# A change to a kernel

A Trainium2 kernel in raw Bass. Each change is traced through the code before it is run; then its result is given, and at the end why.

## The inputs

From the reference program:

~~~python
kernel_name = 'mk_early_fusion_d1_tok_img1024_r4_aae693'
~~~

The reference program's inputs, by name, type and shape:

~~~text
x: float32 [64, 3, 96, 96]
txt: float32 [64, 77, 256]
L0_tok_W: float32 [256, 768]
L0_tok_b: float32 [256]
L0_tok_cls_token: float32 [1, 1, 256]
L0_tok_pos_enc: float32 [1, 37, 256]
L0_attn_W_in: float32 [256, 1024]
L0_attn_conv_w: float32 [512, 4]
L0_attn_conv_b: float32 [512]
L0_attn_W_x: float32 [512, 48]
L0_attn_W_dt: float32 [16, 512]
L0_attn_b_dt: float32 [512]
L0_attn_A_log: float32 [512, 16]
L0_attn_D: float32 [512]
L0_attn_W_out: float32 [512, 256]
L0_ffn_index_b: int32 [512]
L0_ffn_index_t: int32 [512]
L0_ffn_sw1: float32 [128, 256]
L0_ffn_sb1: float32 [128]
L0_ffn_sw2: float32 [128, 256]
L0_ffn_sb2: float32 [128]
L0_ffn_sw3: float32 [256, 128]
L0_ffn_sb3: float32 [256]
L0_ffn_s_ln_g: float32 [128]
L0_ffn_s_ln_b: float32 [128]
L0_ffn_sg_w: float32 [1, 256]
L0_ffn_sg_b: float32 [1]
L0_ffn_eg_w: float32 [8, 256]
L0_ffn_eg_b: float32 [8]
L0_ffn_exp_bias: float32 [8]
L0_ffn_ew1: float32 [8, 128, 256]
L0_ffn_eb1: float32 [8, 128]
L0_ffn_ew2: float32 [8, 128, 256]
L0_ffn_eb2: float32 [8, 128]
L0_ffn_ew3: float32 [8, 256, 128]
L0_ffn_eb3: float32 [8, 256]
L0_ffn_sel_ln_g: float32 [128]
L0_ffn_sel_ln_b: float32 [128]
~~~

## The kernel

This version passes the check below. Parts that the changes do not touch are left out, as marked.

~~~python
from contextlib import ExitStack
import concourse.bass as bass
from concourse import mybir
ALU = mybir.AluOpType
ACT = mybir.ActivationFunctionType
AX = mybir.AxisListType
F32 = mybir.dt.float32
I32 = mybir.dt.int32
P = 128
EPS = 1e-5
BIG = 1e30
A_TOP = -1e-26
ON_POOL = (1, 3, 8, 10, 12, 14)
def fusion_kernel(nc, x_patches, txt_t, tok_w, tok_b, cls_t, pos_t, w_in, conv_w, conv_b, w_x, w_dt, b_dt,
                  a_log, d_skip, w_out, index_b, index_t, sw1, sb1, sw2, sb2, sw3, sb3, s_ln_g, s_ln_b,
                  gate_w, sg_b, eg_b, exp_bias, ew1, eb1, ew2, eb2, ew3, eb3, sel_ln_g, sel_ln_b, out):
    GROUPS, _, FK, IMG2 = x_patches.shape
    SEQ = 2
    IMG = IMG2 // SEQ
    TXT = txt_t.shape[-1]
    T = 1 + IMG + TXT
    TOK = SEQ * T
    DM = out.shape[2]
    DC = DM // P
    DI = d_skip.shape[0] * d_skip.shape[1]
    CH = DI // P
    NQ = 4
    DQ = P // NQ
    J = P // DQ
    NI = a_log.shape[3]
    NS = NQ * NI
    UNITS = CH * NI
    UNIT = J * TOK
    TAPS = conv_w.shape[2]
    PAD = TAPS - 1
    R = w_dt.shape[0]
    H = sw3.shape[0]
    BATCH = GROUPS * SEQ
    ROWS = BATCH * T
    XRING, SLOTS, HRING = 8, 2, 5
    LEAD = 4
    M = index_b.shape[0] * index_b.shape[1]
    MT = M // P
    E = gate_w.shape[2] - 1
    ON_DVE = tuple(k for k in range(UNITS) if k not in ON_POOL)
    N_DVE, N_POOL = len(ON_DVE), len(ON_POOL)
    bc_scratch = nc.dram_tensor("bc_scratch", (2, 2 * NS, TOK), F32, kind="Internal").ap()
    u_scratch = nc.dram_tensor("u_scratch", (2, 2, J, DQ, 2 * TOK), F32, kind="Internal").ap()
    delta_scratch = nc.dram_tensor("delta_scratch", (2, 2, J, DQ, 2 * TOK), F32, kind="Internal").ap()
    h2_scratch = nc.dram_tensor("h2_scratch", (ROWS, DM), F32, kind="Internal").ap()
    h2_groups = h2_scratch.rearrange("(g s t) d -> g t s d", s=SEQ, t=T)
    out_groups = out.rearrange("(g s) t d -> g t s d", s=SEQ)
    out_rows = out.rearrange("b t d -> (b t) d")
    with ExitStack() as whole:
        def sem(name):
            return whole.enter_context(nc.semaphore(name))
        def sb_in(stack, name, shape, dt=F32):
            return stack.enter_context(nc.sbuf_tensor(name, shape, dt))
        psum = whole.enter_context(nc.psum_tensor("psum", [P, 8, 512], F32))
        raw = sb_in(whole, "raw", [P, 2, MT], I32)
        pos_f = sb_in(whole, "pos_f", [P, 2, MT])
        tmp_f = sb_in(whole, "tmp_f", [P, 2, MT])
        ok_f = sb_in(whole, "ok_f", [P, 2, MT])
        row_f = sb_in(whole, "row_f", [P, MT])
        to_f = sb_in(whole, "to_f", [P, MT])
        row_i = sb_in(whole, "row_i", [P, MT], I32)
        to_i = sb_in(whole, "to_i", [P, MT], I32)
        idx_in = sem("idx_in")
        idx_step = sem("idx_step")
        IDX_STEPS = 15
        with ExitStack() as ctx:
# ... lines 72 to 77 left out
            win = sb("win", [P, DC, 2 * DI])
            cw = sb("cw", [P, CH, TAPS])
            cb = sb("cb", [P, CH])
            conv_d = sb("conv_d", [P, CH, TAPS, P])
            wx = sb("wx", [P, CH, 2 * NS + R])
            wdt = sb("wdt", [64, DI])
            a_neg = sb("a_neg", [P, CH, J, NI])
            dsk = sb("dsk", [P, CH])
            skip_w = sb("skip_w", [P, CH, P])
            wout = sb("wout", [P, CH, DM])
# ... lines 88 to 103 left out
            xh = sb("xh", [P, 2, DC, TOK])
# ... lines 105 to 107 left out
            xi = sb("xi", [P, CH, SEQ, PAD + T])
            soft = sb("soft", [P, CH, TOK])
            xs = sb("xs", [P, 2, CH, TOK])
            sz = sb("sz", [P, 2, CH, TOK])
            dbl = sb("dbl", [64, TOK])
            delta = sb("delta", [P, CH, TOK])
            u = sb("u", [P, CH, TOK])
# ... lines 115 to 119 left out
            y = sb("y", [P, 2, CH, TOK])
# ... lines 121 to 169 left out
            at = in_u[:, 0:2 * E * H].rearrange("p (m e h) -> p m e h", m=2, e=E)
# ... lines 171 to 180 left out
            YB, AB, BB, CB = 4, 5, 6, 7
            def slot(k):
                lo = (k % SLOTS) * 1024
                return flat[:, lo:lo + UNIT]
# ... lines 185 to 191 left out
            def gate_of(g):
                return {GROUPS - 2: sq[:, 0], GROUPS - 1: xh[:, 0, 0]}.get(g, gate[:])
            def vv_of(g):
                return {GROUPS - 2: sq[:, 1], GROUPS - 1: xh[:, 0, 1]}.get(g, vv[:])
            def ffn_free(e, g):
                if g == GROUPS - 2:
                    e.wait_ge(var_mm, GROUPS)
                elif g == GROUPS - 1:
                    e.wait_ge(z_mm, 2 * GROUPS)
# ... lines 201 to 219 left out
            def z_bank(half):
                return pair((AB, CB)[half])
# ... lines 222 to 269 left out
                  (xb[:], exp_bias.partition_broadcast(P)), (selg[:], sel_ln_g), (selb[:], sel_ln_b)]
            GW_IN = 16 * len(GW)
            EW = [(e1[:], ew1), (e2[:], ew2), (e3[:], ew3)]
            EW_IN = 16 * len(EW)
            EB = [(eb1b, eb1.partition_broadcast(P)), (eb2b, eb2.partition_broadcast(P)), (eb3r, eb3)]
            EB_IN = 16 * len(EB)
            GATE_STEPS = 17
            xp_in = sem("xp_in")
            txt_in = sem("txt_in")
            tok_mm = sem("tok_mm")
            img_done = sem("img_done")
            cent_mm = sem("cent_mm")
            cent_done = sem("cent_done")
            sq_done = sem("sq_done")
            var_mm = sem("var_mm")
            lnv_done = sem("lnv_done")
            rstd_done = sem("rstd_done")
            xh_done = sem("xh_done")
            xi_mm = sem("xi_mm")
            xi_ev = sem("xi_ev")
            conv_mm = sem("conv_mm")
            xs_done = sem("xs_done")
            z_mm = sem("z_mm")
            sz_done = sem("sz_done")
            dbl_mm = sem("dbl_mm")
            dbl_ev = sem("dbl_ev")
            bc_out = sem("bc_out")
            b_in = sem("b_in")
            c_in = sem("c_in")
            delta_in = (sem("delta_in_lo"), sem("delta_in_hi"))
            u_in = (sem("u_in_lo"), sem("u_in_hi"))
            dt_mm = sem("dt_mm")
            abs_done = sem("abs_done")
            spe_done = sem("spe_done")
            spl_done = sem("spl_done")
            delta_done = sem("delta_done")
            u_out_s = (sem("u_out_lo"), sem("u_out_hi"))
            delta_out_s = (sem("delta_out_lo"), sem("delta_out_hi"))
            u_done = sem("u_done")
            exp_done = sem("exp_done")
            dbu_done = sem("dbu_done")
            scan_done = sem("scan_done")
            c_dve = sem("c_dve")
            c_pool = sem("c_pool")
            red_mm = sem("red_mm")
            y_done = sem("y_done")
# ... lines 316 to 341 left out
            conv_loads = [(win[:], w_in), (cw[:], conv_w), (cb[:], conv_b)]
# ... lines 343 to 353 left out
            DVE_TOKENS = 3 + 2 * DC
            DVE_CONV = DVE_TOKENS + CH * TAPS
            CONST_DVE = DVE_CONV + 8 + CH
            def need(e, semaphore, value):
                if not isinstance(value, int) or value > 0:
                    e.wait_ge(semaphore, value)
            def runs(g):
                return not isinstance(g, int) or 0 <= g < GROUPS
            def over_steps(e, body, first=None, ready=None, later=None, last=None):
                for i in range(-2, GROUPS + 1):
                    if i == -2 and first is not None:
                        first()
                    else:
                        body(i)
                    if i == -1 and ready is not None:
                        ready()
                    if i == 1 and later is not None:
                        later()
                    if i == GROUPS - 1 and last is not None:
                        last()
            def product_done(e, i, k):
                if k in ON_POOL:
                    e.wait_ge(c_pool, N_POOL * i + ON_POOL.index(k) + 1)
                else:
                    e.wait_ge(c_dve, N_DVE * i + ON_DVE.index(k) + 1)
            with nc.Block() as block:
                @block.sync
                def _(sp):
                    def load_patches(g):
                        sp.dma_start(xp[:, :, g % 2], x_patches[g]).then_inc(xp_in, 16)
                    def load_text(g):
                        for s in range(SEQ):
                            sp.dma_start(h0[:, g % HRING, :, s * T + 1 + IMG:(s + 1) * T], txt_t[g, :, :, s]).then_inc(txt_in, 16)
                    def keep_u(g, half):
                        need(sp, u_in[half], 16 * NQ * (g - 1))
                        rows = u_scratch[g % 2, half].rearrange("j d x -> (j d) x")
                        sp.dma_start(rows, u[:, 2 * half:2 * half + 2].rearrange("p c t -> p (c t)")).then_inc(u_out_s[half], 16)
                    def keep_delta(g, half):
                        need(sp, delta_in[half], 16 * NQ * (g - 1))
                        rows = delta_scratch[g % 2, half].rearrange("j d (z t) -> (j d) z t", t=T)
                        sp.dma_start(rows[:, :, 1:],
                                     delta[:, 2 * half:2 * half + 2].rearrange("p c (s t) -> p (c s) t", s=SEQ)[:, :, 1:]
                                     ).then_inc(delta_out_s[half], 16)
                    def spread(rows, dst, half, done):
                        for q in range(NQ):
                            sp.dma_start(dst[q * DQ:(q + 1) * DQ, half].rearrange("p j c t -> p j (c t)"),
                                         rows.rearrange("j d x -> d j x")).then_inc(done[half], 16)
                    def half_free(g, half):
                        need(sp, dbu_done, UNITS * (g - 1) + UNITS // 2 * (half + 1))
                        need(sp, exp_done, UNITS * (g - 1) + UNITS // 2 * (half + 1))
# ... lines 404 to 441 left out
                    def body(i):
# ... lines 443 to 467 left out
                        if runs(i - 3):
                            need(sp, out_out, 16 * (i - 2))
                        if runs(i + 3):
                            need(sp, h2_mm, i - 1)
# ... lines 472 to 511 left out
                def _(pe):
                    def project(p, bank, at):
                        for c in range(2):
                            for k in range(DC):
                                mm = pe.matmul(bank[:, c], win[:, k, at + c * P:at + (c + 1) * P], xh[:, p, k],
                                               start=(k == 0), stop=(k == DC - 1))
                        return mm
                    def bank_c(g):
                        need(pe, xs_done, 2 * g)
                        need(pe, sz_done, 2 * (g - 1))
                    def tokens(g, count):
                        pe.wait_ge(xp_in, 16 * (g + count))
                        bank_c(g)
                        for c in range(DC):
                            for k in range(FK):
                                mm = pe.matmul(tok_ps[:, c, g % 2:g % 2 + count].rearrange("p h t -> p (h t)"), tokw[:, k, c * P:(c + 1) * P],
                                               xp[:, k, g % 2:g % 2 + count].rearrange("p h t -> p (h t)"),
                                               start=(k == 0), stop=(k == FK - 1))
                        mm.then_inc(tok_mm, count)
                    def center(g):
                        pe.wait_ge(img_done, g + 1)
                        pe.wait_ge(txt_in, 16 * SEQ * (g + 1))
                        for c in range(DC):
                            for k in range(DC):
                                mm = pe.matmul(pair(CB)[:, c], (cent_d if c == k else neg_mean)[:], h0[:, g % HRING, k],
                                               start=(k == 0), stop=(k == DC - 1))
                        mm.then_inc(cent_mm, 1)
                    def var(g):
                        pe.wait_ge(sq_done, g + 1)
                        for k in range(DC):
                            mm = pe.matmul(var_ps, mean_w[:], sq[:, k], start=(k == 0), stop=(k == DC - 1))
                        mm.then_inc(var_mm, 1)
                    def proj_x(g, p, half):
                        if half == 0:
                            pe.wait_ge(xh_done, g + 1)
                        elif runs(g - 4):
                            pe.wait_ge(x2t_ev, g - 3)
                        else:
                            need(pe, delta_done, 2 * g)
                        project(p, x_bank(half), 2 * half * P).then_inc(xi_mm, 1)
                    def convolve(g, half):
                        pe.wait_ge(xi_ev, 2 * g + 1 + half)
                        for c in range(2):
                            at = 2 * half + c
                            for t in range(TAPS):
                                mm = pe.matmul(conv_bank(half)[:, c].rearrange("p (s t) -> p s t", s=SEQ), conv_d[:, at, t],
                                               xi[:, at, :, t:t + T], start=(t == 0), stop=(t == TAPS - 1))
                        mm.then_inc(conv_mm, 1)
                    def proj_z(g, p, half):
                        if half == 1 and runs(g + 1):
                            pe.wait_ge(xs_done, 2 * g + 3)
                        elif half == 1:
                            pe.wait_ge(sz_done, 2 * g)
                        elif runs(g - 3):
                            pe.wait_ge(v_done, g - 2)
                        elif runs(g - 2):
                            pe.wait_ge(h2_ev, g - 1)
                        else:
                            pe.wait_ge(delta_done, 2 * g + 1)
                        project(p, z_bank(half), (CH + 2 * half) * P).then_inc(z_mm, 1)
                    def proj_bcdt(g, p):
                        if isinstance(g, int) and g == 0:
                            pe.wait_ge(const_in, CONST_IN)
                        pe.wait_ge(xs_done, 2 * g + 2)
                        for c in range(CH):
                            mm = pe.matmul(dbl_ps, wx[:, c], xs[:, p, c], start=(c == 0), stop=(c == CH - 1))
                        mm.then_inc(dbl_mm, 1)
                    def proj_delta(g):
                        pe.wait_ge(dbl_ev, g + 1)
                        if runs(g - 4):
                            pe.wait_ge(o_done, g - 3)
                        else:
                            need(pe, sz_done, 2 * g - 1)
                        for half in range(2):
                            for c in range(2):
                                mm = pe.matmul(dt_bank(half)[:, c], wdt[32:33 + R, (2 * half + c) * P:(2 * half + c + 1) * P],
                                               dbl[32:33 + R, :], start=True, stop=True)
                            mm.then_inc(dt_mm, 1)
                    def reduce_states(i, k):
                        c, n = k // NI, k % NI
                        y_ps = pair(YB)[:, c % 2]
                        if k % (2 * NI) == 0:
                            need(pe, y_done, CH // 2 * i + c // 2)
# ... lines 595 to 597 left out
                        for j in range(J):
                            mm = pe.matmul(y_ps[j * DQ:(j + 1) * DQ], fold[:], xr[:, k % XRING, j],
                                           start=False, stop=(n == NI - 1))
                        mm.then_inc(red_mm, 1)
                    def out_proj(g):
                        pe.wait_ge(y_done, CH // 2 * (g + 1))
# ... lines 604 to 609 left out
                        for s in range(SEQ):
                            for k in range(DC):
                                pe.matmul(h2_ps[:, s, k * P:(k + 1) * P], h0[:, g % HRING, k, s * T:(s + 1) * T], ident[:],
                                          start=(k == 0), stop=False)
                            for c in range(CH):
                                mm = pe.matmul(h2_ps[:, s], y[:, g % 2, c, s * T:(s + 1) * T], wout[:, c],
                                               start=False, stop=(c == CH - 1))
                        mm.then_inc(h2_mm, 1)
                    def h2_turn(g):
                        pe.wait_ge(h2n_done, g + 1)
                        if runs(g + 3):
                            pe.wait_ge(delta_done, 2 * g + 8)
                        else:
                            pe.wait_ge(x2t_ev, g)
                        for k in range(DC):
                            for s in range(SEQ):
                                mm = pe.transpose(x2t_ps[:, k, s], h2n[0:T, s, k * P:(k + 1) * P], ident[0:T, 0:T])
                        mm.then_inc(x2t_mm, 1)
                    def ffn_in(g):
                        pe.wait_ge(x2t_ev, g + 1)
                        if g < GROUPS - 2:
                            pe.wait_ge(h2_ev, g + 2)
                        else:
                            pe.wait_ge(scan_done, UNITS * GROUPS)
                            pe.wait_ge(c_dve, N_DVE * GROUPS)
                        for a in range(2):
                            for k in range(DC):
                                mm = pe.matmul(f12_ps(g)[:, a], w12[:, k, a * H:(a + 1) * H], x2t[:, k].rearrange("p s t -> p (s t)"),
                                               start=(k == 0), stop=(k == DC - 1))
                        mm.then_inc(f12_mm, 1)
                    def v_center(g):
                        pe.wait_ge(v_done, g + 1)
                        if runs(g + 3):
                            pe.wait_ge(sz_done, 2 * g + 7)
                        elif g == GROUPS - 3:
                            pe.wait_ge(h2_ev, GROUPS)
                        pe.matmul(vc_ps(g), cent_h[:], vv_of(g), start=True, stop=True).then_inc(vc_mm, 1)
                    def v_var(g):
                        pe.wait_ge(vsq_done, g + 1)
                        pe.matmul(vvar_ps(g), mean_w[:], vsq[:], start=True, stop=True).then_inc(vvar_mm, 1)
                    def ffn_out(g):
                        if not isinstance(g, int) or g == 0:
                            pe.wait_ge(bias_in, 16 * 2 * SEQ)
                        elif g == GROUPS - 1:
                            pe.wait_ge(bias_in, 16 * 3 * SEQ)
                        pe.wait_ge(vn_done, g + 1)
                        for s in range(SEQ):
                            pe.matmul(f3_ps(g)[:, s], plus[0:T + 1], h2_of(g)[0:T + 1, s], start=True, stop=False)
                            mm = pe.matmul(f3_ps(g)[:, s], vv_of(g)[:, s * T:(s + 1) * T], w3[:], start=False, stop=True)
                        mm.then_inc(f3_mm, 1)
                    def bias_rows():
                        pe.wait_ge(ew_in, EW_IN)
                        pe.wait_ge(pool_c, 4)
                        pe.wait_ge(sz_done, 2 * GROUPS)
                        for x in range(E):
                            mm = pe.matmul(psum[0:E, CB, 0:DM], selb_e[:, x], e3[:, x], start=(x == 0), stop=(x == E - 1))
                        mm.then_inc(eb3_mm, 1)
# ... lines 667 to 686 left out
                    def body(i):
# ... lines 688 to 692 left out
                        for k in range(UNITS):
# ... lines 694 to 759 left out
                    over_steps(pe, body, first)
                    ga, gz = GROUPS - 2, GROUPS - 1
                    def turn_rows(m):
                        pe.wait_ge(xm_done, m + 1)
                        if m >= 1:
                            pe.wait_ge(xmt_ev, m)
                        for k in range(DC):
                            mm = pe.transpose(psum[:, YB, k * P:(k + 1) * P], xm[:, m, k * P:(k + 1) * P], ident[:])
                        mm.then_inc(xmt_mm, 1)
                    def gates(m):
                        pe.wait_ge(xmt_ev, m + 1)
                        if m == 0:
                            pe.wait_ge(eb3_done, 1)
                        for k in range(DC):
                            mm = pe.matmul(psum[:, CB, m * (1 + E):(m + 1) * (1 + E)], xmt[:, k, m], gw[:, k],
                                           start=(k == 0), stop=(k == DC - 1))
                        mm.then_inc(gate_mm, 1)
                    def hidden(m, j):
                        if m >= 1:
                            pe.wait_ge(a_done, 2 * m - 1 + j)
                        elif j == 0:
                            pe.wait_ge(scan_done, UNITS * GROUPS)
                            pe.wait_ge(c_dve, N_DVE * GROUPS)
                        else:
                            pe.wait_ge(o_done, GROUPS)
                        for half in range(2):
                            for k in range(DC):
                                mm = pe.matmul(psum[:, 2 * j + half, :], xmt[:, k, m],
                                               (e1, e2)[j][:, k, half * 512:(half + 1) * 512],
                                               start=(k == 0), stop=(k == DC - 1))
                        mm.then_inc(h12_mm, 1)
                    def turn_hot():
                        pe.wait_ge(gate_step, GATE_STEPS)
                        for m in range(MT):
                            mm = pe.transpose(psum[0:E, CB, m * P:(m + 1) * P], hot[:, m], ident[:])
                        mm.then_inc(hot_mm, 1)
                    def turn_out(m):
                        pe.wait_ge(zn_done, m + 1)
                        if m >= 1:
                            pe.wait_ge(zt_ev, m)
                        else:
                            pe.wait_ge(o_done, GROUPS)
                        for x in range(E):
                            mm = pe.transpose(psum[:, 4 + x // 4, (x % 4) * P:(x % 4 + 1) * P], a1[:, m, x], ident[:])
                        mm.then_inc(zt_mm, 1)
                    def expert_out(m):
# ... lines 806 to 811 left out
                        for x in range(E):
                            mm = pe.matmul(psum[:, BB + m % 2, 0:DM], zt[:, m % 2, x], e3[:, x], start=False, stop=(x == E - 1))
                        mm.then_inc(e3_mm, 1)
# ... lines 815 to 832 left out
                    turn_hot()
                    hidden(1, 1)
                    hidden(2, 0)
                    hidden(2, 1)
                    turn_out(0)
                    hidden(3, 0)
                    hidden(3, 1)
                    for m in range(1, MT):
                        turn_out(m)
                        expert_out(m - 1)
                    expert_out(MT - 1)
                @block.scalar
                def _(act):
                    def exps(i, p, k):
                        c, n, v = k // NI, k % NI, UNITS * i + k
                        if k == 0:
                            act.wait_ge(delta_in[0], 16 * NQ * (i + 1))
                        if k == UNITS // 2:
                            act.wait_ge(delta_in[1], 16 * NQ * (i + 1))
                        back = (k - SLOTS) % UNITS
                        step = i if k >= SLOTS else i - 1
                        if back in ON_POOL:
                            need(act, scan_done, v - SLOTS + 1)
                        else:
                            need(act, c_dve, N_DVE * step + ON_DVE.index(back) + 1)
                        for j in range(J):
                            ins = nc.scalar.activation(slot(k)[:, j * TOK:(j + 1) * TOK], delta4[:, c // 2, j, c % 2], ACT.Exp,
                                                       scale=a_neg[:, c, j, n:n + 1])
                        ins.then_inc(exp_done, 1)
                    def center_out(g, p):
                        act.wait_ge(cent_mm, g + 1)
                        need(act, z_mm, 2 * g - 2)
                        nc.scalar.activation(xh[:, p], pair(CB), ACT.Copy).then_inc(cent_done, 1)
                    def square(g):
                        nc.scalar.activation(sq[:], pair(CB), ACT.Square).then_inc(sq_done, 1)
                    def rstd_out(g):
                        act.wait_ge(var_mm, g + 1)
                        nc.scalar.activation(lnv[:], var_ps, ACT.Ln, bias=eps[:, 0:1]).then_inc(lnv_done, 1)
                        act.wait_ge(lnv_done, g + 1)
                        nc.scalar.activation(rstd_ps, lnv[:], ACT.Exp, scale=-0.5).then_inc(rstd_done, 1)
                    def x_out(g, half):
                        act.wait_ge(xi_mm, 2 * g + 1 + half)
                        need(act, conv_mm, 2 * g - 1 + half)
                        nc.scalar.activation(xi[:, 2 * half:2 * half + 2, :, PAD:],
                                             x_bank(half).rearrange("p c (s t) -> p c s t", s=SEQ), ACT.Copy).then_inc(xi_ev, 1)
                    def x_silu(g, p, half):
                        act.wait_ge(conv_mm, 2 * g + 1 + half)
                        need(act, red_mm, UNITS * (g - 2) + (2 * half + 1) * NI + 1)
                        for c in range(2):
                            at = 2 * half + c
                            ins = nc.scalar.activation(xs[:, p, at], conv_bank(half)[:, c], ACT.Silu, bias=cb[:, at:at + 1])
                        ins.then_inc(xs_done, 1)
                    def z_silu(g, p, half):
                        act.wait_ge(z_mm, 2 * g + 1 + half)
                        need(act, y_done, CH // 2 * (g - 2) + half + 1)
                        nc.scalar.activation(sz[:, p, 2 * half:2 * half + 2], z_bank(half), ACT.Silu).then_inc(sz_done, 1)
                    def dbl_copy(g):
                        act.wait_ge(dbl_mm, g + 1)
                        need(act, bc_out, 16 * g)
                        nc.scalar.activation(dbl[0:2 * NS + R, :], dbl_ps, ACT.Copy).then_inc(dbl_ev, 1)
                    def softplus_abs(g):
                        act.wait_ge(dt_mm, 2 * g + 2)
                        need(act, delta_done, 2 * g)
                        nc.scalar.activation(in_banks(soft), dt_banks, ACT.Abs).then_inc(abs_done, 2)
                    def softplus_exp(g):
                        act.wait_ge(abs_done, 2 * g + 2)
                        nc.scalar.activation(soft[:], soft[:], ACT.Exp, scale=-1.0).then_inc(spe_done, 1)
                    def softplus_ln(g):
                        act.wait_ge(spe_done, g + 1)
                        nc.scalar.activation(soft[:], soft[:], ACT.Ln, bias=1.0).then_inc(spl_done, 1)
                    def h2_copy(g):
                        act.wait_ge(h2_mm, g + 1)
                        need(act, h2_out, 16 * g)
                        if g < GROUPS - 1:
                            need(act, f3_mm, g - 1)
# ... lines 908 to 915 left out
                    def h2_scale(g):
                        act.wait_ge(rs2_done, g + 1)
                        need(act, x2t_mm, g)
                        for s in range(SEQ):
                            ins = nc.scalar.activation(h2n[0:T, s], h2_of(g)[0:T, s], ACT.Copy, scale=rs2[0:T, s:s + 1])
                        ins.then_inc(h2n_done, 1)
# ... lines 922 to 924 left out
                    def ffn_sigmoid(g):
                        act.wait_ge(f12_mm, g + 1)
                        if g < GROUPS - 2:
                            need(act, v_done, g)
# ... lines 929 to 943 left out
                    def out_copy(g):
                        act.wait_ge(f3_mm, g + 1)
                        need(act, out_out, 16 * g)
# ... lines 947 to 975 left out
                    def body(i):
# ... lines 977 to 981 left out
                        for k in range(UNITS):
# ... lines 983 to 1051 left out
                    def affine(m):
                        act.wait_ge(hot_rs, 4 * m + 4)
                        for x in range(E):
                            ins = nc.scalar.activation(a1[:, m, x], a1[:, m, x], ACT.Identity,
                                                       bias=ebs[:, m, x:x + 1], scale=ers[:, m, x:x + 1])
                        ins.then_inc(zn_done, 1)
# ... lines 1058 to 1063 left out
                    def gate_silu(m):
# ... lines 1065 to 1067 left out
                        nc.scalar.activation(at[:, m % 2], a1[:, m], ACT.Silu).then_inc(at_done, 1)
# ... lines 1069 to 1091 left out
                    nc.scalar.activation(wts[:], two[:], ACT.Exp).then_inc(gate_act, 1)
                    gate_silu(0)
                    act.wait_ge(hot_mm, 1)
                    nc.scalar.activation(hot_t.rearrange("p m t -> p (m t)"), psum[0:E, CB, :], ACT.Copy).then_inc(hot_ev, 1)
                    gate_silu(1)
                    affine(0)
                    gate_silu(2)
                    zt_copy(0)
                    affine(1)
                    gate_silu(3)
                    for m in range(1, MT):
                        zt_copy(m)
                        if m + 1 < MT:
                            affine(m + 1)
                @block.vector
                def _(dve):
                    def scan(i, k):
                        v = UNITS * i + k
                        dve.wait_ge(exp_done, v + 1)
                        dve.wait_ge(dbu_done, v + 1)
                        x = xr[:, k % XRING].rearrange("p j t -> p (j t)")
                        nc.vector.tensor_tensor_scan(x if k in ON_POOL else slot(k), slot(k), x, 0.0,
                                                     ALU.mult, ALU.add).then_inc(scan_done, 1)
                    def times_c(i, p, k):
                        if k in ON_POOL:
                            return
                        if k == ON_DVE[0]:
                            dve.wait_ge(c_in, 16 * NQ * (i + 1))
                        dve.wait_ge(scan_done, UNITS * i + k + 1)
                        nc.vector.tensor_tensor(xr[:, k % XRING], slot(k).rearrange("p (j t) -> p j t", j=J),
                                                cbc[:, p, k % NI].unsqueeze(1).to_broadcast([P, J, TOK]),
                                                ALU.mult).then_inc(c_dve, 1)
                    def y_out(g, p, half):
                        dve.wait_ge(red_mm, UNITS * g + 2 * NI * (half + 1))
                        need(dve, h2_mm, g - 1)
                        nc.vector.tensor_tensor(y[:, p, 2 * half:2 * half + 2], pair(YB), sz[:, p, 2 * half:2 * half + 2],
                                                ALU.mult).then_inc(y_done, 1)
                    def image_tokens(g):
                        dve.wait_ge(tok_mm, g + 1)
                        nc.vector.tensor_tensor(
                            h0[:, g % HRING].rearrange("p c (s t) -> p c s t", s=SEQ)[:, :, :, 1:1 + IMG],
                            tok_ps[:, :, g % 2].rearrange("p c (s t) -> p c s t", s=SEQ),
                            pos[:, :, 1:].unsqueeze(2).to_broadcast([P, DC, SEQ, IMG]), ALU.add).then_inc(img_done, 1)
                    def normalize(g, p):
                        dve.wait_ge(rstd_done, g + 1)
                        dve.wait_ge(cent_done, g + 1)
                        nc.vector.tensor_tensor(xh[:, p], xh[:, p], rstd_ps.unsqueeze(1).to_broadcast([P, DC, TOK]),
                                                ALU.mult).then_inc(xh_done, 1)
                    def first_delta(half):
# ... lines 1141 to 1145 left out
                        if half == 0:
                            dve.wait_ge(delta_done, 1)
                            dve.wait_ge(xs_done, 2)
                            nc.vector.tensor_tensor(u[:, lo:hi], delta[:, lo:hi], xs[:, 0, lo:hi], ALU.mult).then_inc(u_done, 1)
                    def delta_out(g):
                        dve.wait_ge(spl_done, g + 1)
                        need(dve, u_done, 2 * g)
# ... lines 1153 to 1156 left out
                    def ln2_stats(g):
                        dve.wait_ge(h2_ev, g + 1)
                        for s in range(SEQ):
                            ins = nc.vector.bn_stats(st2[0:T, s], h2_of(g)[0:T, s])
                        ins.then_inc(st2_done, 1)
                    def ln2_ready(g):
                        dve.wait_ge(st2_done, g + 1)
                        need(dve, lv2_done, g)
                    def ln2_moments(g):
                        for s in range(SEQ):
                            ins = nc.vector.bn_aggr(mv2[0:T, s], st2[0:T, s])
                        ins.then_inc(mv2_done, 1)
                    def ffn_gate(g):
# ... lines 1170 to 1173 left out
                        if g < GROUPS - 2:
                            need(dve, f3_mm, g)
# ... lines 1176 to 1198 left out
                    def body(i):
# ... lines 1200 to 1205 left out
                        for k in range(UNITS):
# ... lines 1207 to 1231 left out
                    def index(ins):
                        count[0] += 1
                        ins.then_inc(idx_step, 1)
                        dve.wait_ge(idx_step, count[0])
                    def rows():
                        dve.wait_ge(idx_in, 32)
                        index(nc.vector.tensor_copy(pos_f[:], raw[:]))
                        for j, size in ((0, BATCH), (1, T)):
                            index(nc.vector.tensor_scalar(tmp_f[:, j], pos_f[:, j], 0.0, float(size), ALU.is_lt, ALU.mult))
                            index(nc.vector.tensor_tensor(pos_f[:, j], pos_f[:, j], tmp_f[:, j], ALU.add))
                            index(nc.vector.tensor_scalar(tmp_f[:, j], pos_f[:, j], 0.0, float(size - 1), ALU.max, ALU.min))
                            index(nc.vector.tensor_tensor(ok_f[:, j], tmp_f[:, j], pos_f[:, j], ALU.is_equal))
                        index(nc.vector.scalar_tensor_tensor(out=row_f[:], in0=tmp_f[:, 0], scalar=float(T), in1=tmp_f[:, 1],
                                                             op0=ALU.mult, op1=ALU.add))
                        index(nc.vector.tensor_tensor(ok_f[:, 0], ok_f[:, 0], ok_f[:, 1], ALU.mult))
                        index(nc.vector.tensor_scalar(ok_f[:, 0], ok_f[:, 0], -float(2 * ROWS), float(2 * ROWS), ALU.mult, ALU.add))
                        index(nc.vector.tensor_tensor(to_f[:], row_f[:], ok_f[:, 0], ALU.add))
                        index(nc.vector.tensor_copy(row_i[:], row_f[:]))
                        index(nc.vector.tensor_copy(to_i[:], to_f[:]))
                        assert count[0] == IDX_STEPS
                    done = [0]
                    def const(ins):
                        done[0] += 1
                        ins.then_inc(const_dve, 1)
# ... lines 1256 to 1258 left out
                    def first():
# ... lines 1260 to 1290 left out
                        for c in range(CH):
# ... lines 1292 to 1328 left out
                    def choose(ins):
                        steps[0] += 1
                        ins.then_inc(gate_step, 1)
# ... lines 1332 to 1361 left out
                    def gated(m):
                        dve.wait_ge(at_done, m + 1)
                        dve.wait_ge(a_done, 2 * m + 2)
                        nc.vector.tensor_tensor(a1[:, m], at[:, m % 2], a2[:, m % 2], ALU.mult).then_inc(ev_done, 1)
                    def stats(m):
                        dve.wait_ge(ev_done, m + 1)
                        for x in range(E):
                            ins = nc.vector.bn_stats(est[:, m, x], a1[:, m, x])
                        ins.then_inc(est_step, 1)
                        dve.wait_ge(est_step, 3 * m + 1)
                        for x in range(E):
                            ins = nc.vector.bn_aggr(emv[:, m, x], est[:, m, x])
                        ins.then_inc(est_step, 1)
# ... lines 1375 to 1393 left out
                    dve.wait_ge(shared_done, 1)
                    for m in range(MT):
                        shared(m)
                    for m in range(MT):
                        combine(m)
                @block.gpsimd
                def _(pool):
                    def dbu(i, p, k):
                        c, n, v = k // NI, k % NI, UNITS * i + k
                        if k == 0:
                            pool.wait_ge(b_in, 16 * NQ * (i + 1))
                            pool.wait_ge(u_in[0], 16 * NQ * (i + 1))
                        if k == UNITS // 2:
                            pool.wait_ge(u_in[1], 16 * NQ * (i + 1))
                        if isinstance(i, int) and i == 0 and k == 0:
                            pool.wait_ge(const_pe, 1)
                        need(pool, red_mm, v - XRING + 1)
                        nc.gpsimd.tensor_tensor(xr[:, k % XRING], u4[:, c // 2, :, c % 2],
                                                bbc[:, p, n].unsqueeze(1).to_broadcast([P, J, TOK]),
                                                ALU.mult).then_inc(dbu_done, 1)
                    def times_c(i, p, k):
                        if k == ON_POOL[0]:
                            pool.wait_ge(c_in, 16 * NQ * (i + 1))
                        pool.wait_ge(scan_done, UNITS * i + k + 1)
                        nc.gpsimd.tensor_tensor(xr[:, k % XRING], xr[:, k % XRING],
                                                cbc[:, p, k % NI].unsqueeze(1).to_broadcast([P, J, TOK]),
                                                ALU.mult).then_inc(c_pool, 1)
                    def u_out(g, p):
                        pool.wait_ge(delta_done, 2 * g + 2)
                        if g == 0:
                            pool.wait_ge(u_done, 1)
                            nc.gpsimd.tensor_tensor(u[:, 2:], delta[:, 2:], xs[:, p, 2:], ALU.mult).then_inc(u_done, 1)
                            return
                        for half in range(2):
                            need(pool, u_out_s[half], 16 * g)
                        nc.gpsimd.tensor_tensor(u[:], delta[:], xs[:, p], ALU.mult).then_inc(u_done, 2)
                    def expert_constants():
                        nc.gpsimd.memset(half_neg[:], -0.5).then_inc(pool_c, 1)
                        nc.gpsimd.iota(prio_i[:], [[-1, E]], base=E, channel_multiplier=0).then_inc(pool_c, 1)
                        nc.gpsimd.memset(selb_e[:], 0.0).then_inc(pool_c, 1)
                        pool.wait_ge(pool_c, 3)
                        pool.wait_ge(gw_in, GW_IN)
                        nc.gpsimd.tensor_copy(selb_e[:].rearrange("p a b -> p (a b)")[:, 0:E * E:E + 1],
                                              selb[:].to_broadcast([P, E])).then_inc(pool_c, 1)
                        nc.gpsimd.tensor_copy(prio[:], prio_i[:]).then_inc(pool_c, 1)
                    def body(i):
                        p = i % 2
                        q = 1 - p
                        if i == 6:
                            expert_constants()
                        for k in range(UNITS):
                            if runs(i) and k in ON_POOL:
                                times_c(i, p, k)
                            if k + LEAD < UNITS:
                                if runs(i):
                                    dbu(i, p, k + LEAD)
                            elif runs(i + 1):
                                dbu(i + 1, q, k + LEAD - UNITS)
                            if k == 7 and runs(i + 1):
                                u_out(i + 1, q)
                    nc.gpsimd.memset(ident[:], 0.0).then_inc(const_pool, 1)
                    nc.gpsimd.memset(mean_w[:], 1.0 / DM).then_inc(const_pool, 1)
                    nc.gpsimd.memset(plus[:], 1.0).then_inc(const_pool, 1)
                    nc.gpsimd.memset(delta[:], BIG).then_inc(const_pool, 1)
                    nc.gpsimd.memset(xi[:], 0.0).then_inc(const_pool, 1)
                    nc.gpsimd.memset(eps[:], EPS).then_inc(const_pool, 1)
                    pool.wait_ge(const_pool, 6)
                    nc.gpsimd.affine_select(out=ident[:], in_=ident[:], compare_op=ALU.not_equal, fill=1.0, base=0,
                                            pattern=[[-1, P]], channel_multiplier=1).then_inc(const_pool, 1)
                    pool.wait_ge(const_pool, 7)
                    nc.gpsimd.tensor_copy(plus[0:T], ident[0:T, 0:T]).then_inc(const_pool, 1)
                    over_steps(pool, body)
                    pool.wait_ge(exp_done, UNITS * GROUPS)
# ... lines 1467 to 1472 left out
                    def shared_rows():
                        pool.wait_ge(dbu_done, UNITS * GROUPS)
# ... lines 1475 to 1506 left out
def kernel(**inputs):
# ... lines 1508 to 1515 left out
    PATCH, SEQ = 16, 2
    S = HW // PATCH
    G = B // SEQ
    DM = a["tok_W"].shape[0]
    R = a["attn_W_dt"].shape[0]
    E, H, _ = a["ffn_ew1"].shape
# ... lines 1522 to 1547 left out
    T = 1 + S * S + a["txt"].shape[1]
# ... lines 1549 to 1552 left out
~~~

## The check

Each version is built for the chip and then run in the instruction-level simulator with its race detector on. The run must end, and the outputs must be finite and agree with the reference within bounds. A version can fail by a data race, a semaphore race, a deadlock, NaN or inf, wrong values, a read of memory that it has not written, or a refusal by the build. The simulator fills memory that was never written with NaN and refuses most reads of bytes that still belong to an earlier tile.

## Change 1, to the kernel above

~~~diff
--- before.py
+++ after.py
@@ -289,6 +289,8 @@
             xi_ev = sem("xi_ev")
             conv_mm = sem("conv_mm")
             xs_done = sem("xs_done")
+            x0_done = sem("x0_done")
+            z2_mm = sem("z2_mm")
             z_mm = sem("z_mm")
             sz_done = sem("sz_done")
             dbl_mm = sem("dbl_mm")
@@ -559,7 +561,13 @@
                         mm.then_inc(conv_mm, 1)
                     def proj_z(g, p, half):
                         if half == 1 and runs(g + 1):
-                            pe.wait_ge(xs_done, 2 * g + 3)
+                            for c in range(2):
+                                pe.wait_ge((x0_done, xs_done)[c], (g + 2, 2 * g + 3)[c])
+                                for k in range(DC):
+                                    mm = pe.matmul(z_bank(1)[:, c], win[:, k, (CH + 2 + c) * P:(CH + 3 + c) * P], xh[:, p, k],
+                                                   start=(k == 0), stop=(k == DC - 1))
+                                mm.then_inc((z2_mm, z_mm)[c], 1)
+                            return
                         elif half == 1:
                             pe.wait_ge(sz_done, 2 * g)
                         elif runs(g - 3):
@@ -881,8 +889,17 @@
                         for c in range(2):
                             at = 2 * half + c
                             ins = nc.scalar.activation(xs[:, p, at], conv_bank(half)[:, c], ACT.Silu, bias=cb[:, at:at + 1])
+                            if at == 0:
+                                ins.then_inc(x0_done, 1)
                         ins.then_inc(xs_done, 1)
                     def z_silu(g, p, half):
+                        if half == 1 and runs(g + 1):
+                            need(act, y_done, CH // 2 * (g - 1))
+                            act.wait_ge(z2_mm, g + 1)
+                            nc.scalar.activation(sz[:, p, 2], z_bank(1)[:, 0], ACT.Silu)
+                            act.wait_ge(z_mm, 2 * g + 2)
+                            nc.scalar.activation(sz[:, p, 3], z_bank(1)[:, 1], ACT.Silu).then_inc(sz_done, 1)
+                            return
                         act.wait_ge(z_mm, 2 * g + 1 + half)
                         need(act, y_done, CH // 2 * (g - 2) + half + 1)
                         nc.scalar.activation(sz[:, p, 2 * half:2 * half + 2], z_bank(half), ACT.Silu).then_inc(sz_done, 1)
~~~

### Trace

1. The hunks in order.
 - Semaphores: `x0_done` and `z2_mm` are created. `z_mm` and `xs_done` stay.
 - PE `proj_z`, half 1 with `runs(g + 1)`: the single wait on `xs_done` and the call to `project` become two column halves. Column 0 waits on `x0_done >= g + 2` and increments `z2_mm`. Column 1 waits on `xs_done >= 2g + 3` and increments `z_mm`. Both write `z_bank(1)`, from `win` and `xh[:, p]`.
 - ACT `x_silu`: the activation with `at == 0` increments `x0_done`.
 - ACT `z_silu`, half 1 with `runs(g + 1)`: two activations, one per column of `z_bank(1)`, write `sz[:, p, 2]` and `sz[:, p, 3]`, with waits on `z2_mm` and `z_mm`.

2. Semaphore counts of `x0_done`. For each group, `x_silu(g, p, 0)` has at = 0 then 1, so it increments once; half 1 has at = 2, 3 and never increments it. After group g+1 the value is g+2, which is what `(g + 2, 2 * g + 3)[c]` asks for at c = 0. At g = 0 it waits for 2, which is group 1's first Silu. At g = GROUPS - 2 it waits for GROUPS, the last increment. The count closes.

3. Counts of `z2_mm` and `z_mm`. `z2_mm` rises once for each g from 0 to GROUPS - 2, and ACT waits for g+1. `z_mm` gets 1 from half 0 and 1 from column 1 of half 1, so it is 2g+2 after group g, as before. In the last group `runs(g + 1)` is false on both engines, so both take the old path. These counts agree with `center_out`'s wait for `2 * g - 2`, and the increment that it uses comes on the last matmul reading `xh`.

4. Is the reuse of `sz` still guarded? The old wait for half 1 was `CH // 2 * (g - 2) + 2`. NI and CH are not printed as numbers, but `keep_u` uses `u[:, 2 * half:2 * half + 2]`, two halves of two channels, so CH = 4. The old value is 2g-2, and the new `CH // 2 * (g - 1)` is 2g-2. They are the same, and the guard stands.

5. The first new activation carries no increment; only the second raises `sz_done`. The Trainium skill's page on the TensorE states that ScalarE's queue is strict FIFO, so the column 0 Silu precedes the one that signals. `x_silu` also signals on the second of two writes. No missing value for `y_out` follows from this.

6. Could PE and ACT wait on each other? PE's column 0 needs `x_silu(g+1, 0)`'s first Silu, and column 1 needs its second. Neither depends on `z_silu(g, 1)`. The old code already needed `xs_done >= 2g + 3` before `z_silu(g, 1)` could proceed, so ACT must run `x_silu(g+1, 0)` earlier in its stream. No cycle arises.

7. The operands. `z_bank(1)[:, c]` takes the columns `(CH + 2 + c) * P` to `(CH + 3 + c) * P` of `win`. The old call passed `at = (CH + 2) * P` and used `at + c * P`, which is identical. `start=(k == 0)` clears the written bits over the whole bank when column 1 starts. Column 0's group is already finished with `stop` at that point, so its data stays and no sum is lost.

8. Which bank do the two columns share? `YB, AB, BB, CB = 4, 5, 6, 7`, and `z_bank(half)` is `pair((AB, CB)[half])`, so half 1 is bank 7. The tensor is `[P, 8, 512]`, so bank 7 is the last, and `pair(CB)` with its two columns cannot spill into a bank 8. Both columns lie in bank 7, on all 128 partitions.

9. Question: what orders ACT's read of column 0 against PE's write of column 1? ACT reads `z_bank(1)[:, 0]` after `act.wait_ge(z2_mm, g + 1)`. PE, right after the increment of `z2_mm`, waits only for `xs_done >= 2g + 3` and then writes `z_bank(1)[:, 1]`. For g = 0: `z2_mm` reaches 1, ACT may start the Silu on bank 7, and PE waits for `xs_done` 3. That increment comes from an activation earlier in ACT's own queue, not from the z Silu. Neither engine waits for the other between the read and the write. ACT's wait on `z_mm >= 2g + 2` comes after its column 0 read, so it orders only the column 1 read. The same holds for a middle g and for g = GROUPS - 2.

10. The addresses are disjoint, so does it matter? The Trainium skill's PSUM page says that two engines on the same bank and quadrant at once raise a collision, even at different columns, and that the guard must be by bank. A TensorE write against a ScalarE read is one of its measured pairs. The suspicion of step 9 is therefore a bank conflict.

11. Is there a second pair, against the convolution? `conv_bank` is defined in lines left out. The removed wait on `xs_done >= 2g + 3` before writing bank 7, with `proj_x` half 0 following `xh_done` after bank 7's centred values are read, suggests that `conv_bank(0)` is bank 7 too. In that case, PE's column 0 starts after the first Silu while the second reads column 1 of the same bank. This is the same kind of fault, but it rests on an unseen line.

12. Weighing. Counts, `sz` reuse, matmul flags and progress all hold, and the values would be right if the accesses did not meet in time. The forecast is a PSUM bank conflict in bank 7: PE's column 1 write and ACT's column 0 read have no order in either direction, in every group but the last. The likely second pair against `x_silu` has the same nature. The race detector should report it before any output is compared.

Verdict before the run: it fails with a data race (chance of passing: 6 in 100).

### Result

The version failed with a data race.

~~~text
PsumBankConflict: PSUM bank conflict (core 0): PE WRITE(psum) and the earlier Activation READ(psum) both use PSUM bank 7, partitions 0-31, and nothing orders them: the earlier instruction is Activation instruction #31 and engine PE is only synchronized with Activation instructions through #30.
Prior Instruction I-8465 : ACT Activation out=[dt.float32@xs_set+1140:[[1824, 128], [1, 228]]] in=[dt.float32@psum_set+3812:[[4096, 128], [1, 228]], dt.float32@cb_set+1:[[4, 128], [1, 1]], 1, 0] func=ActivationFunctionType.Silu  update:S[xs_done]++1
Current Instruction I-2086 :  PE Matmult wait:S[x0_done]>=2 out=[dt.float32@psum_set+3584:[[4096, 128], [1, 228]]] in=[dt.float32@xh_set:[[912, 128], [1, 228]], dt.float32@win_set+768:[[2048, 128], [1, 128]]] start_tensor_calc=True stop_tensor_calc=False tile_size=(128, 128) tile_position=(0, 0) 
~~~

## Why change 1 failed

Another version passed the same check. Against the failing version (the hunks that bear on the fault; 9 others are left out):

~~~diff
--- before.py
+++ after.py
@@ -289,8 +296,6 @@
             xi_ev = sem("xi_ev")
             conv_mm = sem("conv_mm")
             xs_done = sem("xs_done")
-            x0_done = sem("x0_done")
-            z2_mm = sem("z2_mm")
             z_mm = sem("z_mm")
             sz_done = sem("sz_done")
             dbl_mm = sem("dbl_mm")
@@ -561,13 +566,7 @@
                         mm.then_inc(conv_mm, 1)
                     def proj_z(g, p, half):
                         if half == 1 and runs(g + 1):
-                            for c in range(2):
-                                pe.wait_ge((x0_done, xs_done)[c], (g + 2, 2 * g + 3)[c])
-                                for k in range(DC):
-                                    mm = pe.matmul(z_bank(1)[:, c], win[:, k, (CH + 2 + c) * P:(CH + 3 + c) * P], xh[:, p, k],
-                                                   start=(k == 0), stop=(k == DC - 1))
-                                mm.then_inc((z2_mm, z_mm)[c], 1)
-                            return
+                            pe.wait_ge(xs_done, 2 * g + 3)
                         elif half == 1:
                             pe.wait_ge(sz_done, 2 * g)
                         elif runs(g - 3):
@@ -889,17 +888,8 @@
                         for c in range(2):
                             at = 2 * half + c
                             ins = nc.scalar.activation(xs[:, p, at], conv_bank(half)[:, c], ACT.Silu, bias=cb[:, at:at + 1])
-                            if at == 0:
-                                ins.then_inc(x0_done, 1)
                         ins.then_inc(xs_done, 1)
                     def z_silu(g, p, half):
-                        if half == 1 and runs(g + 1):
-                            need(act, y_done, CH // 2 * (g - 1))
-                            act.wait_ge(z2_mm, g + 1)
-                            nc.scalar.activation(sz[:, p, 2], z_bank(1)[:, 0], ACT.Silu)
-                            act.wait_ge(z_mm, 2 * g + 2)
-                            nc.scalar.activation(sz[:, p, 3], z_bank(1)[:, 1], ACT.Silu).then_inc(sz_done, 1)
-                            return
                         act.wait_ge(z_mm, 2 * g + 1 + half)
                         need(act, y_done, CH // 2 * (g - 2) + half + 1)
                         nc.scalar.activation(sz[:, p, 2 * half:2 * half + 2], z_bank(half), ACT.Silu).then_inc(sz_done, 1)
~~~

The message reports PE's column 0 matmul of `z_bank(1)` against the second Silu of `x_silu(1, 1, 0)`. The write at `psum_set+3584` is 7 × 512, bank 7. The read at `psum_set+3812` is 3584 + 228, column 1 of the same bank, so `conv_bank(0)` is bank 7. The output `xs_set+1140` is 5 × 228, which is `xs[:, 1, 1]`. `win_set+768` is `(CH + 2) * P` with CH = 4, so PE is in `proj_z(0, 0, 1)`.

PE passes on `x0_done` >= 2, raised by the `at == 0` Silu (#30). Silu #31 follows and still reads the bank; its increment is `xs_done`. In the passing kernel `pe.wait_ge(xs_done, 2 * g + 3)` stood before both columns and covered both Silus.

The deciding rule, on the PSUM page and enforced by the message, is that two engines must be ordered per bank and quadrant, even at disjoint columns. The repair restores that wait, and drops `x0_done`, `z2_mm` and the split `z_silu`. This is a true cure: the restored wait alone orders the reported pair. The nine left-out hunks are not printed, so nothing is claimed of them.

A chip would be exposed too: that page measured TensorE write against ScalarE read raising PSUM_COLLISION, with wrong data read. This kernel on a chip: not run.

The trace in hindsight. The outcome was right, but the pair ranked first was not the one reported. Step 11 names the reported pair, PE's column 0 write against the second Silu's read of column 1, and rested on the left-out definition of `conv_bank`. The addresses settle that doubt: `conv_bank(0)` is bank 7.

Step 12 is false where it says "PE's column 1 write and ACT's column 0 read" is the forecast conflict: the report is PE's column 0 write at 3584 against ACT's column 1 read at 3812. Step 9's pair is unordered by the printed lines, but not run, since the simulator stopped earlier. The passing version has neither pair. CH = 4 in step 4 is confirmed by the row length of `cb_set`.

To carry over. When one wait before a PSUM bank is split into per-column waits, find every engine still reading any column of that bank, including the buffer that held it before, and check that the earliest write waits for the last of those reads.
